# Transformer decoder: gated recurrence, attention sublayers, ternary feed-forward and SwiGLU

A Trainium2 kernel in raw Bass, and a series of changes to it. Each change is traced through the code, then its result is given.

The kernel runs a decoder over B = 8 batches of S = 256 tokens and D = 256 features, as blocks in which each engine has its own program. After a block that loads inputs and makes constants comes a gated recurrence: the tensor engine forms the Wz, Wh and Wg products in PSUM banks, the scalar engine applies tanh, and the vector engine mixes, scans and normalises while gpsimd keeps the normalised batch in `x_tok`. Attention sublayers, a ternary-weight feed-forward and a SwiGLU follow, most of them closing with a residual sum and a normalisation. Loops peel the first and last batches around a `Fori`, so that the head of batch b overlaps the tail of batch b - 1. Within a block, order between engines comes from counting semaphores, and most thresholds in the loops are computed from the batch number.

## The inputs

The reference program's inputs, by name, type and shape:

~~~text
x: float32 [8, 256, 256]
ctx_1024: float32 [8, 256, 256]
fside_BxSxS2_0: float32 [8, 256, 256]
mask_Bx1xSxS2_ik1: int32 [8, 1, 256, 256]
mask_Bx1xSxS2_bk0: bool [8, 1, 256, 256]
L0_attn_Wz: float32 [4, 256, 64]
L0_attn_bz: float32 [4, 64]
L0_attn_Wh: float32 [4, 256, 64]
L0_attn_bh: float32 [4, 64]
L0_attn_Wg: float32 [256, 256]
L0_attn_bg: float32 [256]
L0_xattn_Wq: float32 [256, 256]
L0_xattn_bq: float32 [256]
L0_xattn_Wk: float32 [256, 256]
L0_xattn_bk: float32 [256]
L0_xattn_Wv: float32 [256, 256]
L0_xattn_bv: float32 [256]
L0_xattn_Wo: float32 [256, 256]
L0_xattn_bo: float32 [256]
L0_ffn_weight: float32 [256, 256]
L0_ffn_gamma: float32 [256]
L0_ffn_beta: float32 [256]
L1_attn_Wq: float32 [256, 256]
L1_attn_bq: float32 [256]
L1_attn_Wk: float32 [256, 256]
L1_attn_bk: float32 [256]
L1_attn_Wv: float32 [256, 256]
L1_attn_bv: float32 [256]
L1_attn_Wo: float32 [256, 256]
L1_attn_bo: float32 [256]
L1_attn_rel_k: float32 [41, 16]
L1_attn_rel_v: float32 [41, 16]
L1_xattn_Wk: float32 [256, 256]
L1_xattn_bk: float32 [256]
L1_xattn_Wq: float32 [256, 256]
L1_xattn_bq: float32 [256]
L1_xattn_Wv: float32 [256, 256]
L1_xattn_bv: float32 [256]
L1_xattn_Wo: float32 [256, 256]
L1_xattn_bo: float32 [256]
L1_ffn_w_gate: int32 [768, 256]
L1_ffn_w_up: int32 [768, 256]
L1_ffn_w_down: int32 [256, 768]
~~~

## The kernel

This version passes the check below. Parts that the changes do not touch are left out, as marked.

~~~python
from contextlib import ExitStack
import concourse.bass as bass
import numpy as np
from concourse import mybir
F32 = mybir.dt.float32
BF16 = mybir.dt.bfloat16
I32 = mybir.dt.int32
U8 = mybir.dt.uint8
ALU = mybir.AluOpType
ACT = mybir.ActivationFunctionType
AX = mybir.AxisListType
RMAX = bass.bass_isa.ReduceOp.max
RADD = bass.bass_isa.ReduceOp.add
P = 128
B, S, D = 8, 256, 256
H, DH = 16, 16
HID = 768
FT = D // P
TT = S // P
HT = HID // P
REL = 20
NREL = 2 * REL + 1
EPS = 1e-5
QMAX = 127.0
MAGIC = 12582912.0
INV_SCALE = 0.25
VW = 32
WIN = P + 2 * REL
RW = WIN - 1
ZPAD = P
EW = ZPAD + RW
NB = 2 * REL
GRP = 3
NG = (H + GRP - 1) // GRP
COLS = ["bz0", "bz1", "bh0", "bh1", "bg0", "bg1", "x0_bq0", "x0_bq1", "x0_bk0", "x0_bk1",
# ... lines 36 to 38 left out
ROWS = ["x0_bo", "sa_bo", "x1_bo"]
WMATS = ["Wz", "Wh", "Wg", "x0_Wq", "x0_Wk", "x0_Wv", "x0_Wo", "ffn", "sa_Wq", "sa_Wk", "sa_Wv",
         "sa_Wo", "x1_Wq", "x1_Wk", "x1_Wv", "x1_Wo"]
def ge(eng, sem, value):
    if isinstance(value, int) and value <= 0:
        return
    eng.wait_ge(sem, value)
def hold(eng, sem, value):
    if isinstance(value, int) and value <= 0:
        return
    eng.wait_ge(sem, value)
    eng.nop(nofuse=True)
class Steps:
    def __init__(self, eng, sem, batch, per):
        self.eng, self.sem, self.start, self.per, self.n = eng, sem, batch * per, per, 0
    def __call__(self, ins):
        self.n += 1
        ins.then_inc(self.sem, 1)
    def wait(self):
        self.eng.wait_ge(self.sem, self.start + self.n)
    def hold(self):
        hold(self.eng, self.sem, self.start + self.n)
    def end(self):
        assert self.n == self.per, (self.n, self.per)
def rolled(eng, body):
    body(0, True, False)
    body(1, True, True)
    with eng.Fori(2, B) as b:
        body(b, True, True)
    body(B, False, True)
def decoder_kernel(nc, xT, ctxT, fside, mask0, mask1, wmats, cols_d, rows_d, gb, gate_up, down,
                   ident_d, rel_win, rel_v_blocks, out, stages=6):
    ctx = ExitStack()
    with ctx:
        def sb(name, shape, dt=F32):
            return ctx.enter_context(nc.sbuf_tensor(name, shape, dt))
        def sem(name):
            return nc.alloc_semaphore(name)
        bank = [ctx.enter_context(nc.psum_tensor(f"bank{i}", [P, 512], F32)) for i in range(8)]
# ... lines 78 to 81 left out
        W = {n: w_all_mats[:, i, :, :] for i, n in enumerate(WMATS)}
# ... lines 83 to 95 left out
        OT = w_all_mats[:, 0:2, :, :].rearrange("p i k n -> p i (k n)")
# ... lines 97 to 108 left out
        def col(name):
            i = COLS.index(name)
            return cols[:, i:i + 1]
        def row(name):
            i = ROWS.index(name)
            return rows[:, i * D:(i + 1) * D]
# ... lines 115 to 118 left out
        loaded_w = sem("loaded_w")
        loaded_small = sem("loaded_small")
        const_made = sem("const_made")
        N_SMALL = 5 + 1
        skew = nc.dram_tensor("skew_scratch", (B, TT, H, P, EW), F32, kind="Internal").ap()
        band = nc.dram_tensor("band_scratch", (B, TT, H, P, WIN), F32, kind="Internal").ap()
        def batch(t, b):
            return t[:, :, bass.ds(b * S, S)]
        def norm_begin(dve, sem_steps, b, y_ready, y_ready_at, y, with_residual, res_scale=None):
            step = Steps(dve, sem_steps, b, 4)
            ge(dve, y_ready, y_ready_at)
            yv = y[:, :].rearrange("p (t f) -> p t f", t=TT)
            if res_scale is not None:
                step(dve.scalar_tensor_tensor(out=y_sb[:, :, :], in0=yv, scalar=res_scale,
                                              in1=x_tok[:, b, :, :], op0=ALU.mult, op1=ALU.add))
            elif with_residual:
                step(dve.tensor_tensor(y_sb[:, :, :], yv, x_tok[:, b, :, :], ALU.add))
            else:
                step(dve.tensor_copy(y_sb[:, :, :], yv))
            step.wait()
            for t in range(TT):
                last = dve.bn_stats(st[:, t, :], y_sb[:, t, :])
            step(last)
            step.hold()
            for t in range(TT):
                last = dve.bn_aggr(mv[:, t, :], st[:, t, :])
            step(last)
            step.wait()
            step(dve.tensor_scalar(ve[:, :], mv[:, :, 1], EPS, None, ALU.add))
            step.end()
        def norm_end(dve, rstd_ready, b, xn_ready, free_waits):
            for s, v in free_waits:
                ge(dve, s, v)
            dve.wait_ge(rstd_ready, b + 1)
            for t in range(TT):
                last = dve.tensor_scalar(xn[:, t, :], y_sb[:, t, :], mv[:, t, 0:1], rstd[:, t:t + 1],
                                         ALU.subtract, ALU.mult)
            last.then_inc(xn_ready, 1)
        def keep_batch(pool, b, stat, rstd_ready, xn_ready, kept):
            pool.wait_ge(stat, 4 * b + 4)
            pool.tensor_tensor(rstd[:, :], ve[:, :], neghalf[:, :], ALU.pow).then_inc(rstd_ready, 1)
            hold(pool, xn_ready, b + 1)
            pool.tensor_copy(x_tok[:, b, :, :], xn[:, :, :]).then_inc(kept, 1)
        def transpose_tiles(pe, dst, src, done):
            dv = dst[:, :].rearrange("p (f t) -> p f t", f=FT)
            for i in range(TT):
                for j in range(FT):
                    last = pe.transpose(dv[:, j, i * P:(i + 1) * P], src[:, i, j * P:(j + 1) * P],
                                        ident[:, :])
            last.then_inc(done, 1)
        def project_cols(pe, dst, w, rhs, done):
            for m in range(FT):
                for k in range(FT):
                    last = pe.matmul(dst[:, m * S:(m + 1) * S], w[:, k, m * P:(m + 1) * P],
                                     rhs[:, k, :], start=(k == 0), stop=(k == FT - 1))
            last.then_inc(done, 1)
        def project_rows(pe, dst, src, w, bias, done):
            for t in range(TT):
                for k in range(FT):
# ... lines 178 to 183 left out
        def glu_weights():
            return (dist[:, 0, 0:6, :].rearrange("p h s -> p (h s)").rearrange("p (k n) -> p k n", k=FT),
                    dist[:, 0, 6:12, :].rearrange("p h s -> p (h s)").rearrange("p (k n) -> p k n", k=FT),
                    dist[:, 1, 0:6, :])
        def skewed(b, t, h0, first, width):
            base = skew[b, t, h0, 0, P - 1 + first:P - 1 + first + 1]
            return bass.AP(base.tensor, base.offset, [[EW - 1, P], [P * EW, 4], [1, width]])
# ... lines 191 to 216 left out
        with nc.Block(no_gpsimd_drain=True) as block:
            @block.sync
            def _(sp):
                sp.dma_start(x_feat[:, :, 0:S], xT[:, 0:S].rearrange("(k p) n -> p k n", p=P))\
                    .then_inc(loaded_x0, 16)
                for i, n in enumerate(WMATS[:3]):
                    sp.dma_start(W[n][:, :, :], wmats[i].rearrange("(k p) n -> p k n", p=P))\
                        .then_inc(loaded_gru, 16)
                for k in range(FT):
                    sp.dma_start(x_feat[:, k, S:], xT[k * P:(k + 1) * P, S:]).then_inc(loaded_x, 16)
                for i, n in enumerate(WMATS[3:]):
                    sp.dma_start(W[n][:, :, :], wmats[i + 3].rearrange("(k p) n -> p k n", p=P))\
                        .then_inc(loaded_w, 16)
            @block.scalar
            def _(act):
                act.dma_start(cols[:, :], cols_d).then_inc(loaded_small, 16)
                act.dma_start(rows[:, :], rows_d).then_inc(loaded_small, 16)
                act.dma_start(ident[:, :], ident_d).then_inc(loaded_small, 16)
                for k in range(FT):
                    act.dma_start(c_feat[:, k, :], ctxT[k * P:(k + 1) * P, :]).then_inc(loaded_c, 16)
                act.dma_start(rel_rows[:, :], rel_win).then_inc(rel_in, 16)
                act.dma_start(dv2[:, :, :], rel_v_blocks.rearrange("i p n -> p i n")).then_inc(rel_in, 16)
            @block.vector
            def _(dve):
                dve.memset(ones[:, :], 1.0).then_inc(const_made, 1)
                dve.memset(neghalf[:, :], -0.5).then_inc(const_made, 1)
                dve.memset(ones_w[:, :], 1.0).then_inc(const_made, 1)
                dve.memset(vv[:, :, :, DH + 1:VW], 0.0).then_inc(const_made, 1)
                dve.memset(vv[:, :, :, DH:DH + 1], 1.0).then_inc(const_made, 1)
                dve.memset(dist[:, 0, :, 0:ZPAD], 0.0).then_inc(zeros_made, 1)
# ... lines 247 to 251 left out
        hbias = sb("hbias", [P, 4])
        th, za, zz = q_full, kA, kB
        hb, hh, tg, yT = Sx[:, 0, :, :], Sx[:, 1, :, :], Pr[:, 0, :, 0:S], Pr[:, 1, :, 0:S]
        with nc.Block(no_gpsimd_drain=True) as block:
            @block.tensor
            def _(pe):
                pe.wait_ge(loaded_x0, 16)
                pe.wait_ge(loaded_gru, 16 * 3)
                pe.wait_ge(loaded_small, 48)
                def body(b, head, tail):
                    if head:
                        ge(pe, g_tanh, b)
                        project_cols(pe, bank[0], W["Wz"], batch(x_feat, b), gz_mm)
                    if tail:
                        t = b - 1
                        pe.wait_ge(g_h, t + 1)
                        ge(pe, g_gate, t)
                        project_cols(pe, bank[2], W["Wg"], hh, gg_mm)
                    if head:
                        ge(pe, g_h, b)
                        project_cols(pe, bank[1], W["Wh"], batch(x_feat, b), gh_mm)
                    if tail:
                        t = b - 1
                        pe.wait_ge(g_y, t + 1)
                        ge(pe, g_xn, t)
                        transpose_tiles(pe, bank[3], yT, gy_mm)
                        pe.wait_ge(g_xn, t + 1)
                        ge(pe, g_evac, t)
                        transpose_tiles(pe, bank[4], xn, gx_mm)
                body(0, True, False)
                pe.wait_ge(loaded_x, 16 * FT)
                body(1, True, True)
                with pe.Fori(2, B) as b:
                    body(b, True, True)
                body(B, False, True)
            @block.scalar
            def _(act):
                act.wait_ge(g_half, 1)
                def body(b, head, tail):
                    if head:
                        act.wait_ge(gz_mm, b + 1)
                        ge(act, g_h, b)
                        for m in range(FT):
                            last = act.activation(th[:, m, :], bank[0][:, m * S:(m + 1) * S],
                                                  ACT.Tanh, bias=hbias[:, m:m + 1], scale=0.5)
                        last.then_inc(g_tanh, 1)
                    if tail:
                        t = b - 1
                        act.wait_ge(gg_mm, t + 1)
                        ge(act, g_y, t)
                        for m in range(FT):
                            last = act.activation(tg[:, m, :], bank[2][:, m * S:(m + 1) * S],
                                                  ACT.Tanh, bias=hbias[:, 2 + m:3 + m], scale=0.5)
                        last.then_inc(g_gate, 1)
                        hold(act, gx_mm, t + 1)
                        act.activation(batch(x_feat, t),
                                       bank[4][:, :].rearrange("p (f t) -> p f t", f=FT), ACT.Copy)\
                            .then_inc(g_evac, 1)
                rolled(act, body)
            @block.vector
            def _(dve):
                dve.wait_ge(loaded_small, 48)
                dve.tensor_scalar(hbias[:, 0:2], cols[:, 0:2], 0.5, None, ALU.mult)
                dve.tensor_scalar(hbias[:, 2:4], cols[:, 4:6], 0.5, None, ALU.mult).then_inc(g_half, 1)
                dve.wait_ge(loaded_x0, 16)
                def body(b, head, tail):
                    if head:
                        zstep = step = Steps(dve, g_zsteps, b, 2)
                        dve.wait_ge(g_tanh, b + 1)
                        dve.tensor_scalar(za[:, :, :], th[:, :, :], -0.5, 0.5, ALU.mult, ALU.add)
                        step(dve.tensor_scalar(zz[:, :, :], th[:, :, :], 0.5, 0.5, ALU.mult, ALU.add))
                        step.wait()
                        dve.wait_ge(gh_mm, b + 1)
                        for m in range(FT):
                            last = dve.scalar_tensor_tensor(
                                out=hb[:, m, :], in0=bank[1][:, m * S:(m + 1) * S],
                                scalar=cols[:, 2 + m:3 + m], in1=zz[:, m, :], op0=ALU.add,
                                op1=ALU.mult)
                        step(last)
                    if tail:
                        t = b - 1
                        step = Steps(dve, g_steps, t, 1)
                        dve.wait_ge(g_gate, t + 1)
                        ge(dve, gy_mm, t)
                        step(dve.scalar_tensor_tensor(out=yT, in0=tg, scalar=1.0, in1=hh,
                                                      op0=ALU.add, op1=ALU.mult))
                        step.wait()
                        dve.scalar_tensor_tensor(out=yT, in0=yT, scalar=0.5, in1=batch(x_feat, t),
                                                 op0=ALU.mult, op1=ALU.add).then_inc(g_y, 1)
                        step.end()
                    if head:
                        zstep.wait()
                        ge(dve, gg_mm, b)
                        for m in range(FT):
                            last = dve.tensor_tensor_scan(hh[:, m, :], za[:, m, :], hb[:, m, :], 0.0,
                                                          ALU.mult, ALU.add)
                        last.then_inc(g_h, 1)
                        zstep.end()
                    if tail:
                        t = b - 1
                        norm_begin(dve, g_stat, t, gy_mm, t + 1, bank[3], False)
                        norm_end(dve, g_rstd, t, g_xn, [(gx_mm, t), (g_kept, t)])
                body(0, True, False)
                dve.wait_ge(loaded_x, 16 * FT)
                body(1, True, True)
                with dve.Fori(2, B) as b:
                    body(b, True, True)
                body(B, False, True)
                dve.wait_ge(g_kept, B)
            @block.gpsimd
            def _(pool):
                pool.wait_ge(const_made, 5)
                with pool.Fori(0, B) as b:
                    keep_batch(pool, b, g_stat, g_rstd, g_xn, g_kept)
            @block.sync
            def _(sp):
                hold(sp, zeros_made, 1)
                for b in range(B):
                    for t in range(TT):
                        sp.dma_start(skew[b, t, :, :, 0:ZPAD].rearrange("h p e -> p h e"),
                                     dist[:, 0, :, 0:ZPAD]).then_inc(skew_zeroed, 16)
                hold(sp, skew_zeroed, 16 * B * TT)
                hold(sp, loaded_w, 16 * (len(WMATS) - 3))
                hold(sp, loaded_c, 16 * FT)
                hold(sp, rel_in, 16 * 2)
        def ffn():
# ... lines 378 to 397 left out
            W_ = W["ffn"]
            with nc.Block(no_gpsimd_drain=True) as block:
                @block.sync
                def _(sp):
                    sp.dma_start(norm_gb[:, :, :], gb.rearrange("(o a) d -> o a d", o=1)
                                 .broadcast_to([P, 2, D])).then_inc(gb_in, 16)
                @block.vector
                def _(dve):
                    step = Steps(dve, w_steps, 0, 8)
                    step(dve.tensor_scalar(wneg, W_[:, :, :], -1.0, None, ALU.mult))
                    step.wait()
                    step(dve.tensor_tensor(absw, W_[:, :, :], wneg, ALU.max))
                    step.wait()
                    dve.tensor_reduce(wst[:, 0:1], absw, AX.XY, ALU.add).then_inc(w_sum, 1)
                    dve.tensor_copy(ident_bf[:, :], ident[:, :])
                    dve.wait_ge(w_all, 1)
                    step(dve.tensor_scalar(sc[:, 0:1], wall[:, 0:1], 1.0 / (D * D), 0.7, ALU.mult, ALU.mult))
                    step.wait()
                    step(dve.tensor_scalar(wmask, absw, sc[:, 0:1], None, ALU.is_gt))
                    step.wait()
                    step(dve.tensor_tensor(absw, absw, wmask, ALU.mult))
                    step.wait()
                    dve.tensor_reduce(wst[:, 1:2], absw, AX.XY, ALU.add)
                    dve.tensor_reduce(wst[:, 2:3], wmask, AX.XY, ALU.add).then_inc(w_sum, 1)
                    dve.wait_ge(w_sum, 2)
                    dve.tensor_scalar(absw, W_[:, :, :], sc[:, 0:1], None, ALU.is_gt)
                    step(dve.tensor_scalar(wmask, wneg, sc[:, 0:1], None, ALU.is_gt))
                    step.wait()
                    dve.tensor_tensor(tern[:, :, :], absw, wmask, ALU.subtract).then_inc(tern_ready, 1)
                    dve.wait_ge(w_all, 2)
                    step(dve.tensor_scalar(sc[:, 1:2], wall[:, 2:3], 1.0, None, ALU.max))
                    step.wait()
                    step(dve.reciprocal(sc[:, 2:3], sc[:, 1:2]))
                    step.wait()
                    step.end()
                    step = Steps(dve, a_steps, 0, 4)
                    step(dve.tensor_scalar(sc[:, 3:4], wall[:, 1:2], sc[:, 2:3], None, ALU.mult))
                    dve.wait_ge(gb_in, 16)
                    with dve.Fori(0, B) as b:
# ... lines 437 to 443 left out
                        st_(last)
                        st_.wait()
                        st_(dve.tensor_scalar(ve[:, :], mv[:, :, 1], EPS, None, ALU.add))
                        r_ = Steps(dve, r_steps, b, 3)
# ... lines 448 to 451 left out
                        r_(last)
                        r_.wait()
                        dve.wait_ge(rstd_ready, b + 1)
                        for t in range(TT):
                            last = dve.scalar_tensor_tensor(out=x_aff[:, b, t, :], in0=y_sb[:, t, :],
                                                            scalar=rstd[:, t:t + 1], in1=norm_gb[:, 1, :],
                                                            op0=ALU.mult, op1=ALU.add)
                        r_(last)
                        r_.wait()
                        r_(dve.tensor_reduce(amax[:, bass.ds(b, 1)], x_aff[:, b, :, :], AX.XY, ALU.max,
                                             apply_absolute_value=True))
# ... lines 463 to 465 left out
                    step(dve.tensor_scalar(sc[:, 4:5], pmax[:, 1:2], 1e-8, 1.0 / QMAX, ALU.max, ALU.mult))
                    step.wait()
                    step(dve.reciprocal(sc[:, 5:6], sc[:, 4:5]))
                    step(dve.tensor_scalar(sc[:, 3:4], sc[:, 3:4], sc[:, 4:5], None, ALU.mult))
                    step.wait()
                    step.end()
                @block.gpsimd
                def _(pool):
                    pool.wait_ge(w_sum, 1)
                    pool.partition_all_reduce(wall[:, 0:1], wst[:, 0:1], P, RADD).then_inc(w_all, 1)
                    pool.wait_ge(w_sum, 2)
                    pool.partition_all_reduce(wall[:, 1:3], wst[:, 1:3], P, RADD).then_inc(w_all, 1)
                    with pool.Fori(0, B) as b:
                        pool.wait_ge(stat, 3 * b + 3)
                        pool.tensor_tensor(rstd[:, :], ve[:, :], neghalf[:, :], ALU.pow)\
                            .then_inc(rstd_ready, 1)
                    pool.wait_ge(part_max, 1)
                    pool.partition_all_reduce(pmax[:, 1:2], pmax[:, 0:1], P, RMAX).then_inc(all_max, 1)
# ... lines 484 to 488 left out
            with nc.Block(no_gpsimd_drain=True) as block:
                @block.vector
                def _(dve):
                    def body(b, head, tail):
                        if head:
                            step = Steps(dve, q_steps, b, 3)
                            step(dve.tensor_scalar(qu, x_aff[:, b, :, :], sc[:, 5:6], QMAX, ALU.mult, ALU.min))
                            step.wait()
                            step(dve.tensor_scalar(qv, qu, -QMAX, MAGIC, ALU.max, ALU.add))
                            step.wait()
                            ge(dve, qt_mm, b)
                            step(dve.tensor_scalar(q_tok[:, 0, :, :], qv, MAGIC, None, ALU.subtract))
                            step.end()
                        if tail:
                            t = b - 1
                            norm_begin(dve, n_steps, t, y_mm, t + 1, bank[1], True, sc[:, 3:4])
                            norm_end(dve, rstd2, t, xn_ready, [(xt_mm, t), (kept, t)])
                    rolled(dve, body)
                    dve.wait_ge(kept, B)
                @block.gpsimd
                def _(pool):
                    with pool.Fori(0, B) as b:
                        keep_batch(pool, b, n_steps, rstd2, xn_ready, kept)
                @block.scalar
                def _(act):
                    def body(b, head, tail):
                        if head:
                            act.wait_ge(qt_mm, b + 1)
                            ge(act, y_mm, b)
                            act.activation(q_feat[:, 0, :, :], qt, ACT.Copy).then_inc(q_sb, 1)
                        if tail:
                            t = b - 1
                            hold(act, xt_mm, t + 1)
                            act.activation(batch(x_feat, t),
                                           bank[2][:, :].rearrange("p (f t) -> p f t", f=FT), ACT.Copy)\
                                .then_inc(xt_sb, 1)
                    rolled(act, body)
                @block.tensor
                def _(pe):
                    def body(b, head, tail):
                        if head:
                            pe.wait_ge(q_steps, 3 * b + 3)
                            ge(pe, q_sb, b)
                            for i in range(TT):
                                for j in range(FT):
                                    last = pe.transpose(qt[:, j, i * P:(i + 1) * P],
                                                        q_tok[:, 0, i, j * P:(j + 1) * P], ident_bf[:, :])
                            last.then_inc(qt_mm, 1)
                            pe.wait_ge(q_sb, b + 1)
                            ge(pe, xn_ready, b)
                            project_rows(pe, bank[1], q_feat[:, 0, :, :], tern, None, y_mm)
                        if tail:
                            t = b - 1
                            pe.wait_ge(xn_ready, t + 1)
                            ge(pe, xt_sb, t)
                            transpose_tiles(pe, bank[2], xn, xt_mm)
                    rolled(pe, body)
        def swiglu():
# ... lines 547 to 554 left out
            PAIRS = HT // 2
# ... lines 556 to 590 left out
                def _(act):
                    def body(b):
                        for j in range(PAIRS):
                            n = PAIRS * b + j
                            act.wait_ge(g_mm, n + 1)
                            ge(act, prod, n if j == 0 else n - 1)
                            act.activation(tanh[j % 2], g_banks[j][:, :].rearrange("p (i t) -> p i t", i=2),
                                           ACT.Tanh, scale=0.5).then_inc(th_sb, 1)
                    body(0)
                    with act.Fori(1, B) as b:
                        body(b)
# ... lines 602 to 632 left out
                def _(pool):
                    with pool.Fori(0, B) as b:
                        pool.wait_ge(n_steps, 4 * b + 4)
                        pool.tensor_tensor(rstd[:, :], ve[:, :], neghalf[:, :], ALU.pow)\
                            .then_inc(rstd2, 1)
                @block.sync
                def _(sp):
                    with sp.Fori(0, B) as b:
                        hold(sp, xn_ready, b + 1)
                        sp.dma_start(out[b].rearrange("(t p) f -> p t f", p=P), xn[:, :, :])\
                            .then_inc(stored, 16)
                    hold(sp, stored, 16 * B)
        def relative_logits():
# ... lines 646 to 650 left out
            HP = H // FT
# ... lines 652 to 663 left out
                def _(dve):
                    qc = cols[:, COLS.index("sa_bq0"):COLS.index("sa_bq0") + 2]
                    dve.tensor_tensor(dv[:, :], dv2[:, 0, :], dv2[:, 1, :], ALU.subtract)
                    for i in range(HP):
                        dve.tensor_scalar(rel_blocks[:, i * NB:(i + 1) * NB], rel_rows[:, :],
                                          col("rel_first"), col(f"head{i}"), ALU.subtract, ALU.mult)
                    last = dve.tensor_scalar(qb[:, 0:2], qc, INV_SCALE, None, ALU.mult)
                    last.then_inc(prep, 1)
                    def body(b):
                        copies(dve, b, 0)
                    body(0)
                    with dve.Fori(1, B) as b:
                        body(b)
                @block.scalar
                def _(act):
                    act.wait_ge(prep, 1)
                    def body(b):
                        act.wait_ge(q_mm, b + 1)
                        ge(act, r_mm, FT * TT * b)
                        for m in range(FT):
                            last = act.activation(q_full[:, m, :], bank[7][:, m * S:(m + 1) * S],
                                                  ACT.Identity, bias=qb[:, m:m + 1], scale=INV_SCALE)
                        last.then_inc(q_sb, 1)
                        copies(act, b, 1)
                    body(0)
                    with act.Fori(1, B) as b:
                        body(b)
                @block.tensor
                def _(pe):
                    pe.wait_ge(prep, 1)
                    def body(b):
                        project_cols(pe, bank[7], W["sa_Wq"], batch(x_feat, b), q_mm)
                        pe.wait_ge(q_sb, b + 1)
                        for m in range(FT):
                            for t in range(TT):
                                ge(pe, r_sb[t], FT * (b - 1) + m + 1)
                                pe.matmul(bank[TT * m + t][:, 0:HP * NB], q_full[:, m, t * P:(t + 1) * P],
                                          rel_blocks[:, :], start=True, stop=True).then_inc(r_mm, 1)
                    body(0)
                    with pe.Fori(1, B) as b:
                        body(b)
                @block.sync
                def _(sp):
                    with sp.Fori(0, B) as b:
                        for c in range(2):
                            for t in range(TT):
                                hold(sp, r_sb[t], FT * b + c + 1)
                                sp.dma_start(skew[b, t, H // 2 * c:H // 2 * (c + 1), :, ZPAD:EW]
                                             .rearrange("h p e -> p h e"),
                                             rw[:, t, H // 2 * c:H // 2 * (c + 1), :])\
                                    .then_inc(r_out[c][t], 16)
                    for c in range(2):
                        for t in range(TT):
                            hold(sp, r_out[c][t], 16 * B)
        def attention(name, kind):
# ... lines 719 to 742 left out
            if rel:
                T = dict(back=1, normed=2, ct01=3, ct01_sb=4, ct2=4, ct2_sb=5, w2=5, w2_sb=6, at=7, at_sb=8,
                         y=8, stat=9, xn=10, xt=11, xt_sb=12, q=10, k=12)
            else:
                T = dict(back=1, normed=2, at=3, at_sb=4, y=5, stat=6, xn=8, xt=9, xt_sb=10, q=7, k=11)
            OT_LOW = 10
            HP = H // FT
            def stepped(eng, first, body):
                first()
                body(0, True, True, False)
                body(1, True, True, True)
                with eng.Fori(2, B - 1) as b:
                    body(b, True, True, True)
                body(B - 1, True, False, True)
                body(B, False, False, True)
            with nc.Block(no_gpsimd_drain=True) as block:
                @block.tensor
                def _(pe):
# ... lines 761 to 784 left out
                    def weigh(b, h):
# ... lines 786 to 790 left out
                        if h == 8 and isinstance(b, int) and b == 0:
                            pe.wait_ge(bias_sb, 1)
                        g, c = h % 4, h // 4 % 2
                        for k in range(TT):
# ... lines 795 to 798 left out
                    def turn_back(t, cur):
                        for i in range(2):
                            pe.wait_ge(ot_sb[i], t + 1)
                        pe.wait_ge(k_sb, FT * (t + 2 if cur else B))
                        for tt in range(TT):
                            for j in range(H // 4):
# ... lines 805 to 831 left out
                    def tail_steps(t, cur):
# ... lines 833 to 838 left out
                        def turn_x():
                            pe.wait_ge(xn_ready, t + 1)
                            transpose_tiles(pe, mis["xt"], xn, xt_mm)
                        steps = [(T["back"], lambda: turn_back(t, cur))]
# ... lines 843 to 851 left out
                        project_cols(pe, mis["k"], wk, batch(kv, b), k_mm)
                    def project_v(b):
                        pe.wait_ge(q_sb, b + 1)
                        pe.wait_ge(v_staged, b + 1)
                        project_rows(pe, mis["v"], v_src, wv, None, v_mm)
                    def first():
                        project_q(0)
                        project_k(0)
                        project_v(0)
                        pe.wait_ge(bv_wide, 1)
                        for m in range(FT):
                            pe.matmul(bank[5][:, 0:D], aT[:, m, 0:P], wo[:, m, :], start=(m == 0), stop=False)
                        pe.matmul(bank[5][:, 0:D], ones[:, :], row(f"{name}_bo"), start=False, stop=True)\
                            .then_inc(bias_mm, 1)
                        scores(0, 0)
                        scores(0, 1)
                    def body(b, cur, nxt, tail):
                        steps = tail_steps(b - 1, cur) if tail else []
                        for h in range(H):
                            if cur and h + 2 < H:
                                scores(b, h + 2)
                            if nxt and h + 2 >= H:
                                scores(b + 1, h + 2 - H)
# ... lines 875 to 891 left out
                def _(act):
                    act.wait_ge(prep, 1)
                    def turned(b, h):
                        act.wait_ge(t_mm, H * b + h + 1)
                        ge(act, pv_mm, H * b + h - 1)
                        act.activation(PTs[:, h % 2, :, :],
                                       bank[2 + h % 2][:, :].rearrange("p (k q) -> p k q", k=TT),
                                       ACT.Copy).then_inc(pt_sb[h % 2], 1)
                    def copy_q(b):
                        act.wait_ge(q_mm, b + 1)
                        ge(act, q_split, HP * b)
# ... lines 903 to 906 left out
                    def copy_ot(b, i):
                        act.wait_ge(pv_mm, H * b + 8 * (i + 1))
                        ge(act, back_mm, b)
                        act.activation(OT[:, i, :], bank[4 + i][:, :], ACT.Copy).then_inc(ot_sb[i], 1)
                    def body(b, cur, nxt, tail):
                        t = b - 1
                        for h in range(H):
# ... lines 914 to 931 left out
                            if tail:
                                if rel:
                                    for r, at_step in enumerate((T["ct01_sb"], T["ct01_sb"], T["ct2_sb"])):
                                        if h == at_step:
                                            act.wait_ge(ct_mm, 3 * t + r + 1)
                                            ge(act, w2_mm, t)
                                            act.activation(bT[0:GRP * NB, 4 * r:4 * r + 4, :],
                                                           bank[7 - r % 2][0:GRP * NB, :]
                                                           .rearrange("p (i q) -> p i q", i=4),
                                                           ACT.Copy).then_inc(ct_sb, 1)
                                if h == T["at_sb"]:
                                    act.wait_ge(at_mm, t + 1)
                                    act.activation(aT[:, :, :],
                                                   mis["at"][:, :].rearrange("p (f t) -> p f t", f=FT),
                                                   ACT.Copy).then_inc(at_sb, 1)
                                if h == T["xt_sb"]:
                                    hold(act, xt_mm, t + 1)
                                    act.activation(batch(x_feat, t),
                                                   mis["xt"][:, :].rearrange("p (f t) -> p f t", f=FT),
                                                   ACT.Copy).then_inc(xt_sb, 1)
                    def first():
                        copy_q(0)
                        act.wait_ge(bias_mm, 1)
                        act.activation(bias_rep[:, :], bank[5][:, 0:D], ACT.Copy).then_inc(bias_sb, 1)
                    stepped(act, first, body)
                @block.vector
                def _(dve):
                    qc = cols[:, COLS.index(f"{name}_bq0"):COLS.index(f"{name}_bq0") + 2]
                    last = dve.tensor_scalar(qb[:, 0:2], qc, INV_SCALE, None, ALU.mult)
                    kb = cols[:, COLS.index(f"{name}_bk0"):COLS.index(f"{name}_bk0") + 2]
                    for m in range(FT):
                        if rel:
                            wide = dve.tensor_scalar(aT[:, m, 0:P], ones_w[:, 0:P], col(f"{name}_bv{m}"),
                                                     col("rel_v_last"), ALU.mult, ALU.add)
                        else:
                            wide = dve.tensor_scalar(aT[:, m, 0:P], ones_w[:, 0:P], col(f"{name}_bv{m}"),
                                                     None, ALU.mult)
                    wide.then_inc(bv_wide, 1)
                    if rel:
                        dve.tensor_scalar(kbias[:, 0:2], kb, col("rel_first"), None, ALU.add)
# ... lines 972 to 1015 left out
                    def build_bias(b):
                        ge(dve, s_max, TT * H * b)
                        if kind == "bias":
                            dve.wait_ge(mask_built, b + 1)
                            dve.wait_ge(bias_in, 16 * (b + 1))
                            dve.tensor_tensor(bias[:, :, :], mask_f[:, :, :], bias_f[:, :, :],
                                              ALU.add).then_inc(bias_built, 1)
                        else:
                            dve.wait_ge(mask_in, 16 * (b + 1))
# ... lines 1025 to 1027 left out
                    def normalise(t):
# ... lines 1029 to 1034 left out
                        step(last)
                        step.wait()
                        for i in range(TT):
                            last = dve.tensor_tensor(
                                at[:, i, :].rearrange("p (h d) -> p h d", h=H), ov[i][:, :, 0:DH],
                                rl[:, i, :].unsqueeze(2).broadcast_to([P, H, DH]), ALU.mult)
                        last.then_inc(normed if rel else attn_ready, 1)
                    def add_relative(t):
                        dve.wait_ge(w2_mm, t + 1)
# ... lines 1044 to 1051 left out
                        step(last)
                        step.wait()
                        step.end()
                        dve.tensor_tensor(at[:, :, :], at[:, :, :], w2[:, :, :], ALU.add)\
                            .then_inc(attn_ready, 1)
                    def body(b, cur, nxt, tail):
# ... lines 1058 to 1060 left out
                        for h in range(H):
# ... lines 1062 to 1084 left out
                                copy_k(b + 1, 0)
                            if nxt and h == H - 1:
                                copy_k(b + 1, 1)
                            if tail:
                                if h == T["normed"]:
                                    normalise(t)
                                if rel and h == T["w2_sb"]:
                                    add_relative(t)
                                if h == T["stat"]:
                                    dve.wait_ge(biased, t + 1)
                                    norm_begin(dve, stat, t, y_mm, t + 1, mis["y"], True)
                                if h == T["xn"]:
                                    norm_end(dve, rstd_ready, t, xn_ready, [(xt_mm, t), (kept, t)])
                    def first():
                        for m in range(FT):
                            copy_k(0, m)
                    stepped(dve, first, body)
                    dve.wait_ge(kept, B)
                @block.gpsimd
                def _(pool):
                    def stage(b):
                        if isinstance(b, int):
                            ge(pool, v_mm, b)
                        else:
                            hold(pool, v_mm, b)
                        pool.tensor_copy(v_src[:, :, :], batch(kv, b)).then_inc(v_staged, 1)
                        if isinstance(b, int) and b == 0:
                            pool.wait_ge(bias_sb, 1)
                        for i in range(TT):
                            last = pool.tensor_tensor(x_tok[:, b, i, :], x_tok[:, b, i, :], bias_rep[:, :],
                                                      ALU.add)
                        last.then_inc(biased, 1)
                        if kind == "bias":
                            hold(pool, bias_built, b)
                            hold(pool, mask_in, 16 * (b + 1))
                            pool.tensor_scalar(mask_f[:, :, :], mask_i[:, :, :], 0.0, -1e30,
                                               ALU.is_equal, ALU.mult).then_inc(mask_built, 1)
                    def split_q(b):
                        hold(pool, q_sb, b + 1)
                        for i in range(HP):
                            hold(pool, s_mm, H * (b - 1) + HP + i + 1)
# ... lines 1126 to 1136 left out
                def store_bands(sp, load):
                    def stores(b, load_next):
                        for h in range(H):
                            hold(sp, c_sb, H * b + h + 1)
                            for t, src in enumerate((cw0[:, h % 2, :], cw1[:, h % 2, P - REL:S + REL])):
                                sp.dma_start(band[b, t, h, :, :], src).then_inc(c_out[h % 2][t], 16)
                            if h % 4 == 3:
                                load_next(b, h // 4)
# ... lines 1145 to 1218 left out
            def _(sp):
                for b in range(B):
                    sp.dma_start(out[b].rearrange("(t p) f -> p t f", p=P), x_tok[:, b, :, :])\
                        .then_inc(stored, 16)
                hold(sp, stored, 16 * B)
    return nc
_INS = ["xT", "ctxT", "fside", "mask0", "mask1", "wmats", "cols", "rows", "gb", "gate_up", "down",
        "ident", "rel_win", "rel_v_blocks"]
def lay_out(x, ctx_1024, fside_BxSxS2_0, mask_Bx1xSxS2_ik1, mask_Bx1xSxS2_bk0, w):
# ... lines 1228 to 1248 left out
    col["rel_first"] = np.tile(rel_k[0], P // DH)
    col["rel_last"] = np.tile(rel_k[-1], P // DH)
    col["rel_v_last"] = np.tile(rel_v[-1], P // DH)
    rel_win = np.tile(rel_k[1:].T, (P // DH, 1))
# ... lines 1253 to 1266 left out
def kernel(x, ctx_1024, fside_BxSxS2_0, mask_Bx1xSxS2_ik1, mask_Bx1xSxS2_bk0, **w):
# ... lines 1268 to 1273 left out
    for name in _INS:
        a = np.ascontiguousarray(data[name])
        arrays[f"in_{name}"] = a
        args.append(nc.dram_tensor(f"in_{name}", a.shape, mybir.dt.from_np(a.dtype),
                                   kind="ExternalInput").ap())
    args.append(nc.dram_tensor("out_x", (B, S, D), F32, kind="ExternalOutput").ap())
# ... lines 1280 to 1282 left out
STAGES = 6
~~~

## The check

Each version is built for the chip and then run in the instruction-level simulator with its race detector on. The run must end, and the outputs must be finite and agree with the reference within bounds. A version can fail by a data race (a PSUM bank conflict among them), a semaphore race, a deadlock, NaN or inf, wrong values, a read of memory that it has not written, or a refusal by the build. The simulator fills memory that was never written with NaN and refuses most reads of bytes that still belong to an earlier tile.

## Change 1, to the kernel above

~~~diff
--- before.py
+++ after.py
@@ -125,19 +125,19 @@
         def batch(t, b):
             return t[:, :, bass.ds(b * S, S)]
         def norm_begin(dve, sem_steps, b, y_ready, y_ready_at, y, with_residual, res_scale=None):
-            step = Steps(dve, sem_steps, b, 4)
+            step = Steps(dve, sem_steps, b, 4 if with_residual else 3)
             ge(dve, y_ready, y_ready_at)
             yv = y[:, :].rearrange("p (t f) -> p t f", t=TT)
+            src = y_sb if with_residual else yv
             if res_scale is not None:
                 step(dve.scalar_tensor_tensor(out=y_sb[:, :, :], in0=yv, scalar=res_scale,
                                               in1=x_tok[:, b, :, :], op0=ALU.mult, op1=ALU.add))
             elif with_residual:
                 step(dve.tensor_tensor(y_sb[:, :, :], yv, x_tok[:, b, :, :], ALU.add))
-            else:
-                step(dve.tensor_copy(y_sb[:, :, :], yv))
-            step.wait()
+            if with_residual:
+                step.wait()
             for t in range(TT):
-                last = dve.bn_stats(st[:, t, :], y_sb[:, t, :])
+                last = dve.bn_stats(st[:, t, :], src[:, t, :])
             step(last)
             step.hold()
             for t in range(TT):
@@ -146,16 +146,16 @@
             step.wait()
             step(dve.tensor_scalar(ve[:, :], mv[:, :, 1], EPS, None, ALU.add))
             step.end()
-        def norm_end(dve, rstd_ready, b, xn_ready, free_waits):
+        def norm_end(dve, rstd_ready, b, xn_ready, free_waits, y=y_sb):
             for s, v in free_waits:
                 ge(dve, s, v)
             dve.wait_ge(rstd_ready, b + 1)
             for t in range(TT):
-                last = dve.tensor_scalar(xn[:, t, :], y_sb[:, t, :], mv[:, t, 0:1], rstd[:, t:t + 1],
+                last = dve.tensor_scalar(xn[:, t, :], y[:, t, :], mv[:, t, 0:1], rstd[:, t:t + 1],
                                          ALU.subtract, ALU.mult)
             last.then_inc(xn_ready, 1)
-        def keep_batch(pool, b, stat, rstd_ready, xn_ready, kept):
-            pool.wait_ge(stat, 4 * b + 4)
+        def keep_batch(pool, b, stat, rstd_ready, xn_ready, kept, steps=4):
+            pool.wait_ge(stat, steps * (b + 1))
             pool.tensor_tensor(rstd[:, :], ve[:, :], neghalf[:, :], ALU.pow).then_inc(rstd_ready, 1)
             hold(pool, xn_ready, b + 1)
             pool.tensor_copy(x_tok[:, b, :, :], xn[:, :, :]).then_inc(kept, 1)
@@ -287,14 +287,14 @@
             @block.scalar
             def _(act):
                 act.wait_ge(g_half, 1)
+                def z_tanh(b):
+                    act.wait_ge(gz_mm, b + 1)
+                    ge(act, g_zsteps, 2 * (b - 1) + 1)
+                    for m in range(FT):
+                        last = act.activation(th[:, m, :], bank[0][:, m * S:(m + 1) * S],
+                                              ACT.Tanh, bias=hbias[:, m:m + 1], scale=0.5)
+                    last.then_inc(g_tanh, 1)
                 def body(b, head, tail):
-                    if head:
-                        act.wait_ge(gz_mm, b + 1)
-                        ge(act, g_h, b)
-                        for m in range(FT):
-                            last = act.activation(th[:, m, :], bank[0][:, m * S:(m + 1) * S],
-                                                  ACT.Tanh, bias=hbias[:, m:m + 1], scale=0.5)
-                        last.then_inc(g_tanh, 1)
                     if tail:
                         t = b - 1
                         act.wait_ge(gg_mm, t + 1)
@@ -303,11 +303,20 @@
                             last = act.activation(tg[:, m, :], bank[2][:, m * S:(m + 1) * S],
                                                   ACT.Tanh, bias=hbias[:, 2 + m:3 + m], scale=0.5)
                         last.then_inc(g_gate, 1)
+                    if not isinstance(b, int) or b < B - 1:
+                        z_tanh(b + 1)
+                    if tail:
                         hold(act, gx_mm, t + 1)
                         act.activation(batch(x_feat, t),
                                        bank[4][:, :].rearrange("p (f t) -> p f t", f=FT), ACT.Copy)\
                             .then_inc(g_evac, 1)
-                rolled(act, body)
+                z_tanh(0)
+                body(0, True, False)
+                body(1, True, True)
+                with act.Fori(2, B - 1) as b:
+                    body(b, True, True)
+                body(B - 1, True, True)
+                body(B, False, True)
             @block.vector
             def _(dve):
                 dve.wait_ge(loaded_small, 48)
@@ -318,6 +327,7 @@
                     if head:
                         zstep = step = Steps(dve, g_zsteps, b, 2)
                         dve.wait_ge(g_tanh, b + 1)
+                        ge(dve, g_h, b)
                         dve.tensor_scalar(za[:, :, :], th[:, :, :], -0.5, 0.5, ALU.mult, ALU.add)
                         step(dve.tensor_scalar(zz[:, :, :], th[:, :, :], 0.5, 0.5, ALU.mult, ALU.add))
                         step.wait()
@@ -350,7 +360,8 @@
                     if tail:
                         t = b - 1
                         norm_begin(dve, g_stat, t, gy_mm, t + 1, bank[3], False)
-                        norm_end(dve, g_rstd, t, g_xn, [(gx_mm, t), (g_kept, t)])
+                        norm_end(dve, g_rstd, t, g_xn, [(gx_mm, t), (g_kept, t)],
+                                 bank[3][:, :].rearrange("p (t f) -> p t f", t=TT))
                 body(0, True, False)
                 dve.wait_ge(loaded_x, 16 * FT)
                 body(1, True, True)
@@ -362,7 +373,7 @@
             def _(pool):
                 pool.wait_ge(const_made, 5)
                 with pool.Fori(0, B) as b:
-                    keep_batch(pool, b, g_stat, g_rstd, g_xn, g_kept)
+                    keep_batch(pool, b, g_stat, g_rstd, g_xn, g_kept, 3)
             @block.sync
             def _(sp):
                 hold(sp, zeros_made, 1)
~~~

The GRU block's normalisation now reads bank[3] directly instead of a copy in y_sb, with three counted steps, and the scalar engine runs z_tanh one batch earlier under a wait on g_zsteps. Two things are to be checked: whether bank[3] keeps a batch's values until norm_end has read them, and whether z_tanh overwrites th only after the reads for za and zz are done.

In this block `bank[3]` is written by `transpose_tiles(pe, bank[3], yT, gy_mm)`. `norm_begin` waits for `gy_mm` at t + 1, and two `bn_stats` read the bank through `src`. Two `tensor_scalar` in `norm_end` read it again, and the second adds 1 to `g_xn`. The tensor engine passes `pe.wait_ge(g_xn, t + 1)` before it reaches the next batch's transposes, so all four reads precede the overwrite. The counted steps are `bn_stats`, `bn_aggr` and `ve`: 3 a batch, which `keep_batch` matches with `steps * (b + 1)`. Residual callers still count 4.

In batch b - 1 two `tensor_scalar` read `th`, first for `za`, then for `zz`; the second lifts `g_zsteps` to 2 * (b - 1) + 1. The Trainium skill's page "PSUM — Partial Sum Buffer" gives VectorE a strict FIFO and updates at completion, so `ge(act, g_zsteps, 2 * (b - 1) + 1)` covers both reads. `z_tanh` runs for 0, then 1 to 7. It no longer carries `g_h`, so `ge(dve, g_h, b)` itself puts the write of `za` behind the scans of batch b - 1.

Verdict: it passes the check.

Result: the version passed the check.

## Change 2, on top of change 1

~~~diff
--- before.py
+++ after.py
@@ -258,10 +258,10 @@
                 pe.wait_ge(loaded_x0, 16)
                 pe.wait_ge(loaded_gru, 16 * 3)
                 pe.wait_ge(loaded_small, 48)
+                def z_product(b):
+                    ge(pe, g_tanh, b)
+                    project_cols(pe, bank[0], W["Wz"], batch(x_feat, b), gz_mm)
                 def body(b, head, tail):
-                    if head:
-                        ge(pe, g_tanh, b)
-                        project_cols(pe, bank[0], W["Wz"], batch(x_feat, b), gz_mm)
                     if tail:
                         t = b - 1
                         pe.wait_ge(g_h, t + 1)
@@ -270,6 +270,8 @@
                     if head:
                         ge(pe, g_h, b)
                         project_cols(pe, bank[1], W["Wh"], batch(x_feat, b), gh_mm)
+                    if not isinstance(b, int) or 0 < b < B - 1:
+                        z_product(b + 1)
                     if tail:
                         t = b - 1
                         pe.wait_ge(g_y, t + 1)
@@ -278,11 +280,14 @@
                         pe.wait_ge(g_xn, t + 1)
                         ge(pe, g_evac, t)
                         transpose_tiles(pe, bank[4], xn, gx_mm)
+                z_product(0)
                 body(0, True, False)
                 pe.wait_ge(loaded_x, 16 * FT)
+                z_product(1)
                 body(1, True, True)
-                with pe.Fori(2, B) as b:
+                with pe.Fori(2, B - 1) as b:
                     body(b, True, True)
+                body(B - 1, True, True)
                 body(B, False, True)
             @block.scalar
             def _(act):
@@ -327,7 +332,6 @@
                     if head:
                         zstep = step = Steps(dve, g_zsteps, b, 2)
                         dve.wait_ge(g_tanh, b + 1)
-                        ge(dve, g_h, b)
                         dve.tensor_scalar(za[:, :, :], th[:, :, :], -0.5, 0.5, ALU.mult, ALU.add)
                         step(dve.tensor_scalar(zz[:, :, :], th[:, :, :], 0.5, 0.5, ALU.mult, ALU.add))
                         step.wait()
~~~

The Wz product moves into z_product, issued one batch ahead on the tensor engine, and the vector engine's wait on g_h before it writes za is dropped. Two things are to be checked: whether tensor_tensor_scan has finished reading za before the next batch's write to za, and whether z_product writes bank[0] only after z_tanh has read the previous batch from it.

Two `tensor_tensor_scan` per batch read the halves of `za`, and the second one's increment of `g_h` marks their end. In batch 1 the vector engine passes `dve.wait_ge(g_tanh, b + 1)`, a threshold of 2, and writes all of `za`. That second increment comes from `z_tanh(1)`, which needs `gz_mm` at 2 and `g_zsteps` at 1. `z_product(1)` follows the wait on `loaded_x`, itself waits for `g_tanh` at 1, and stands before `body(1, True, True)`, where the tensor engine first waits for `g_h`. The vector engine's own `zstep.wait()` covers the products into `hb`, not the scans issued after it.

So no wait on this path implies `g_h` at 1. `hb` is protected, because `gh_mm` follows `ge(pe, g_h, b)`, but `za` is written before that wait. The Trainium skill's page "VectorE: DVE Perf Modes" lets an op that is not held start before its predecessor ends, so queue order does not complete the scans.

`bank[0]` is safe: `z_product(b)` waits for `g_tanh` at b, raised by the last activation of `z_tanh(b - 1)`. The write to `za` races with the scan's read.

Verdict: it fails with a data race.

Result: the version failed with a data race.

~~~text
RaceCondition: Single-core race (core 0)
WRITE(kA) without proper synchronization with prior op READ(kA) which is DVE instruction #13, but this WRITE is only synchronized with DVE instructions through #12.
Prior Instruction I-334 : DVE TensorScalarPtr wait:S[gru_zsteps]>=2 out=[dt.float32@Sx_set+512:[[1024, 128], [1, 256]]] in=[dt.float32@kA_set:[[512, 128], [1, 256]], 0, dt.float32@Sx_set:[[1024, 128], [1, 256]]] op0=AluOpType.mult reverse0=False op1=AluOpType.add reverse1=False apply_transpose=False is_tensor_scalar_addr=False is_scalar_tensor_tensor=True is_tensor_tensor_scan=True negate_second_output=False 
[cut]
~~~

## Change 3, on top of change 1

~~~diff
--- before.py
+++ after.py
@@ -258,10 +258,10 @@
                 pe.wait_ge(loaded_x0, 16)
                 pe.wait_ge(loaded_gru, 16 * 3)
                 pe.wait_ge(loaded_small, 48)
+                def z_product(b):
+                    ge(pe, g_tanh, b)
+                    project_cols(pe, bank[0], W["Wz"], batch(x_feat, b), gz_mm)
                 def body(b, head, tail):
-                    if head:
-                        ge(pe, g_tanh, b)
-                        project_cols(pe, bank[0], W["Wz"], batch(x_feat, b), gz_mm)
                     if tail:
                         t = b - 1
                         pe.wait_ge(g_h, t + 1)
@@ -270,6 +270,8 @@
                     if head:
                         ge(pe, g_h, b)
                         project_cols(pe, bank[1], W["Wh"], batch(x_feat, b), gh_mm)
+                    if not isinstance(b, int) or 0 < b < B - 1:
+                        z_product(b + 1)
                     if tail:
                         t = b - 1
                         pe.wait_ge(g_y, t + 1)
@@ -278,11 +280,14 @@
                         pe.wait_ge(g_xn, t + 1)
                         ge(pe, g_evac, t)
                         transpose_tiles(pe, bank[4], xn, gx_mm)
+                z_product(0)
                 body(0, True, False)
                 pe.wait_ge(loaded_x, 16 * FT)
+                z_product(1)
                 body(1, True, True)
-                with pe.Fori(2, B) as b:
+                with pe.Fori(2, B - 1) as b:
                     body(b, True, True)
+                body(B - 1, True, True)
                 body(B, False, True)
             @block.scalar
             def _(act):
~~~

The Wz product moves out of the head of the tensor engine's body into z_product, which is issued one batch ahead, before the transposes of the tail. Two things are to be checked: whether z_product overwrites bank[0] only after z_tanh has read the previous batch, and whether the peeled calls and the shortened Fori give every batch exactly one increment of gz_mm.

`bank[0]` is read by two activations in `z_tanh`, one per half, and the last adds 1 to `g_tanh`. `z_product(b)` begins with `ge(pe, g_tanh, b)`, and the b-th increment belongs to `z_tanh(b - 1)`, so batch b - 1 has been read before the bank is rewritten. The wait can be met: `z_tanh(b - 1)` needs `gz_mm` at b, from the preceding `z_product`, and `g_zsteps` at 2 * (b - 2) + 1, from the vector engine's batch b - 2. Neither depends on the tail transposes that now follow the product. The write of `za` remains behind `ge(dve, g_h, b)`, hence behind the previous scans.

`z_product(0)` precedes `body(0, True, False)`, where `0 < b` is false and nothing is added. `z_product(1)` follows `pe.wait_ge(loaded_x, 16 * FT)`, so its features are in place. `body(1, True, True)` issues batch 2, and the five trips of `pe.Fori(2, B - 1)` issue 3 to 7. At 7 the test `b < B - 1` fails, as it does at 8. The eight increments of `gz_mm` meet the waits `b + 1` for b = 0 to 7.

Verdict: it passes the check.

Result: the version passed the check.
